# A change to a kernel

A Trainium2 kernel in Tile for eight cores. Each change is traced through the code before it is run; then its result is given, and at the end why.

## The inputs

From the reference program:

~~~python
kernel_name = 'mk_prb_d1_jaxref_r4_38bd3c'
_drawn_inputs = setup_float32
def setup_float32(seed: int=0):
    np.random.seed(seed)
    _w = jnp.asarray
    def _L0_attn_setup():
        import jax, jax.numpy as jnp
        import numpy as np
        K_FACTOR = 0.5
        key = jax.random.key(0)
        k1, k2, k3, k4 = jax.random.split(key, 4)
        B, S, H, I = (1, 512, 1024, 2752)
        x = jax.random.normal(k1, (B, S, H), dtype=jnp.float32)
        w_gate = jax.random.normal(k2, (I, H), dtype=jnp.float32) * 0.02
        w_up = jax.random.normal(k3, (I, H), dtype=jnp.float32) * 0.02
        w_down = jax.random.normal(k4, (H, I), dtype=jnp.float32) * 0.02
        return {'x': x, 'w_gate': w_gate, 'w_up': w_up, 'w_down': w_down}
    _L0_attn_in = _L0_attn_setup()
    def _L0_ffn_setup():
        import jax, jax.numpy as jnp
        import numpy as np
        HID, INT, LAT, NE, K = (1024, 2048, 512, 8, 2)
        LN_EPS = 1e-05
        def _layernorm(x, gamma, beta):
            mu = jnp.mean(x, axis=-1, keepdims=True)
            var = jnp.var(x, axis=-1, keepdims=True)
            return (x - mu) * jax.lax.rsqrt(var + LN_EPS) * gamma + beta
        key = jax.random.key(0)
        ks = jax.random.split(key, 8)
        s = lambda d: 1.0 / np.sqrt(d)
        return {'hidden_states': jax.random.normal(ks[0], (4, 512, HID), jnp.float32), 'gate_w': jax.random.normal(ks[1], (HID, NE), jnp.float32) * s(HID), 'up_w': jax.random.normal(ks[2], (HID, INT), jnp.float32) * s(HID), 'down_w': jax.random.normal(ks[3], (INT, HID), jnp.float32) * s(INT), 'fc1_w': jax.random.normal(ks[4], (HID, LAT), jnp.float32) * s(HID), 'fc2_w': jax.random.normal(ks[5], (LAT, HID), jnp.float32) * s(LAT), 'expert_w': jax.random.normal(ks[6], (LAT, LAT), jnp.float32), 'ln_gamma': jnp.ones((HID,), jnp.float32), 'ln_beta': jnp.zeros((HID,), jnp.float32)}
    _L0_ffn_in = _L0_ffn_setup()
    _d = {'L0_attn_x': _L0_attn_in['x'], 'L0_attn_w_gate': _L0_attn_in['w_gate'], 'L0_attn_w_up': _L0_attn_in['w_up'], 'L0_attn_w_down': _L0_attn_in['w_down'], 'L0_ffn_gate_w': _L0_ffn_in['gate_w'], 'L0_ffn_up_w': _L0_ffn_in['up_w'], 'L0_ffn_down_w': _L0_ffn_in['down_w'], 'L0_ffn_fc1_w': _L0_ffn_in['fc1_w'], 'L0_ffn_fc2_w': _L0_ffn_in['fc2_w'], 'L0_ffn_expert_w': _L0_ffn_in['expert_w'], 'L0_ffn_ln_gamma': _L0_ffn_in['ln_gamma'], 'L0_ffn_ln_beta': _L0_ffn_in['ln_beta']}
    _x0 = _d['L0_attn_x']
    _d['L0_attn_x'] = jax.random.normal(jax.random.fold_in(jax.random.key(0), 1), (4, 512, 1024), dtype=_x0.dtype)
    del _x0
    return _d
def setup_float32(seed=0):
    import zlib
    import numpy as np
    out = dict(_drawn_inputs(seed))
    spreads = {'L0_ffn_ln_gamma': (1.0, 0.2), 'L0_ffn_ln_beta': (0.0, 0.1)}
    factors = {}
    for name, (base, spread) in spreads.items():
        noise = np.random.default_rng([zlib.crc32(name.encode()), seed]).standard_normal(out[name].shape)
        drawn = base * np.exp(spread * noise) if base else spread * noise
        out[name] = jnp.asarray(drawn.astype(out[name].dtype))
    for name, factor in factors.items():
        out[name] = (out[name] * factor).astype(out[name].dtype)
    return out
def setup_inputs():
    return {k: jnp.asarray(v).astype(jnp.bfloat16) for k, v in setup_float32(0).items()}
~~~

## The kernel

This version passes the check below.

~~~python
from concourse import mybir
import concourse.bass as bass
from concourse.libnrt import PhysicalAddress, get_dma_mask_from_physical, logical_to_physical_core_id
AF = mybir.ActivationFunctionType
ALU = mybir.AluOpType
BF = mybir.dt.bfloat16
F32 = mybir.dt.float32
I16 = mybir.dt.int16
KB = 1024
I_DIM = 2752
NCH = 22
KEEP0 = 1376
FIRST, SECOND = 1, 0
PARTS = (
    (FIRST, 0, 512, 0),
    (FIRST, 512, 512, 1),
    (SECOND, 0, 256, 2),
    (SECOND, 256, 256, 3),
    (SECOND, 512, 256, 4),
    (SECOND, 768, 128, 5),
    (SECOND, 896, 128, 5),
)
STORES = (
    (FIRST, 0, 512),
    (FIRST, 512, 512),
    (SECOND, 0, 256),
    (SECOND, 256, 256),
    (SECOND, 512, 256),
    (SECOND, 768, 256),
)
NCHUNKS = [(0, 256), (256, 256), (512, 512), (1024, 512), (1536, 512), (2048, 512), (2560, 192)]
GP = [(0, 256), (256, 256), (512, 512), (1024, 512), (1536, 512), (2048, 512), (2560, 192)]
DP = [(0, 8), (8, 15), (15, 22)]
UP = [(0, 256), (256, 512), (768, 512), (1280, 512), (1792, 512), (2304, 448)]
NWARM = 41
GROUPS = [list(range(8))]
def input_shard_spec():
    a8 = ("core_a", "core_b", "hbm")
    return {
        "L0_attn_x": (("core_a", "core_b"), "hbm", None),
        "L0_attn_w_gate": (None, a8),
        "L0_attn_w_up": (None, a8),
        "L0_attn_w_down": (a8, None),
        "L0_ffn_fc1_w": (a8, None),
    }
def kernel(tc, ins, outs):
    nc = tc.nc
    x_d = ins["L0_attn_x"][0, :, :].rearrange("(t p) h -> p t h", p=128)
    with tc.sbuf_pool(name="arena", bufs=1) as ar, tc.sbuf_pool(name="small", bufs=1) as sm, tc.psum_pool(
        name="mm", bufs=8
    ) as pm, tc.manual_schedule():
        gT = ar.tile([128, 8, I_DIM + 8], BF, name="gT", offset=0)
        dT = ar.tile([128, 8, NCH, 128], BF, name="dT", offset=0)
        uT = ar.tile([128, 8, I_DIM], BF, name="uT", offset=44 * KB)
        fin = ar.tile([128, 2, 8, 1024], BF, name="fin", offset=44 * KB)
        y = ar.tile([128, 2, 1024], F32, name="y", offset=76 * KB)
        xb = ar.tile([128, 2, 1024], BF, name="xb", offset=84 * KB)
        upw = ar.tile([128, 8, 2048], BF, name="upw", offset=88 * KB)
        dnw = ar.tile([128, 16, 1024], BF, name="dnw", offset=88 * KB)
        fold = ar.tile([128, 8, 512], BF, name="fold", offset=56 * KB)
        fold_r = ar.tile([128, 512], BF, name="fold_r", offset=64 * KB)
        fc2 = ar.tile([128, 4, 1024], BF, name="fc2", offset=48 * KB)
        sfd = ar.tile([128, 2 * NCH + 5, 128], BF, name="sfd", offset=128 * KB)
        sT = sfd[:, 0 : 2 * NCH, :].rearrange("p (t c) f -> p t c f", t=2)
        f_T = sfd[:, 2 * NCH : 2 * NCH + 4, :]
        S0 = 128 * KB + 256 * (2 * NCH + 5)
        W5 = 5632
        AB = 2 * I_DIM
        s_f = ar.tile([128, NCH * 128 + 640], BF, name="s1", offset=S0 + W5)
        s_t = [ar.tile([128, NCH * 128], BF, name="s0", offset=S0), s_f]
        rl = ar.tile([128, 2, 512], BF, name="rl", offset=S0 + 1 * W5)
        S0 += 1280
        ab = [ar.tile([128, I_DIM], BF, name="ab%d" % t, offset=S0 + 2 * W5 + t * AB) for t in range(2)]
        pT = ar.tile([128, NCH, 256], BF, name="pT", offset=S0 + 2 * W5 + 2 * AB)
        junk = [ar.tile([128, I_DIM], BF, name="junk%d" % t, offset=S0 + 4 * W5 + (2 + t) * AB) for t in range(2)]
        gam = ar.tile([128, 1024], BF, name="gam", offset=124 * KB)
        bet = ar.tile([128, 1024], BF, name="bet", offset=126 * KB)
        g_T = ar.tile([128, I_DIM], BF, name="g_T", offset=S0 + 4 * W5 + 3 * AB)
        u_T = ar.tile([128, I_DIM], BF, name="u_T", offset=S0 + 4 * W5 + 4 * AB)
        d_T = ar.tile([128, NCH, 128], BF, name="d_T", offset=S0 + 4 * W5 + 4 * AB)
        R0 = S0 + 5 * W5 + 4 * AB
        xT = ar.tile([128, 8, 256], BF, name="xT", offset=R0)
        hT = ar.tile([128, 16, 256], BF, name="hT", offset=R0 + 4 * KB)
        exw = ar.tile([128, 4, 512], BF, name="exw", offset=R0 + 12 * KB)
        eo = ar.tile([128, 4, 256], BF, name="eo", offset=R0 + 12 * KB)
        x1 = ar.tile([128, 2, 1024], BF, name="x1", offset=120 * KB)
        xn = ar.tile([128, 2, 1024], BF, name="xn", offset=S0 + 2 * W5 + AB)
        idn = sm.tile([128, 128], BF, name="idn")
        ones = sm.tile([128, 128], BF, name="ones")
        G0 = S0 + 4 * W5 + 2 * AB
        diag = ar.tile([128, 128], BF, name="diag", offset=G0)
        thrB = [ar.tile([128, 128], BF, name="thrB%d" % t, offset=G0 + 256 * (t + 1)) for t in range(2)]
        mhalf = sm.tile([128, 1], F32, name="mhalf")
        st = sm.tile([128, 2, 2, 6], F32, name="st")
        mv = sm.tile([128, 2, 2], F32, name="mv")
        rstd = sm.tile([128, 2], F32, name="rstd")
        lg = sm.tile([128, 2, 8], F32, name="lg")
        t8 = sm.tile([128, 2, 8], F32, name="t8")
        rw = sm.tile([128, 2], F32, name="rw")
        cand = sm.tile([128, 1], F32, name="cand")
        cnt = sm.tile([128, 1], F32, name="cnt")
        okb = sm.tile([128, 1], F32, name="okb")
        eps = sm.tile([128, 1], F32, name="eps")
        nb = sm.tile([128, 1], F32, name="nb")
        asum = sm.tile([128, 1], F32, name="asum")
        q = sm.tile([128, 1], F32, name="q")
        scr = sm.tile([128, 16], BF, name="scr")
        thr = [sm.tile([128, 1], I16, name="thr%d" % t) for t in range(2)]
        def after(first, load):
            tc.add_manual_dep(
                load.ins,
                first.ins.name,
                mybir.DependencyInfo(mybir.DependencyClass.Sync, mybir.DependencyReason.DATA),
                reason="behind the exchange",
            )
        upw_d = ins["L0_ffn_up_w"][:, :].rearrange("(c p) f -> p c f", p=128)
        def upw_load(lo, n):
            return nc.sync.dma_start(out=upw[:, :, lo : lo + n], in_=upw_d[:, :, lo : lo + n])
        for t in range(2):
            for h in range(2):
                nc.sync.dma_start(out=x1[:, t, 512 * h : 512 * h + 512], in_=x_d[:, t, 512 * h : 512 * h + 512])
        upw_load(0, 256)
        upw_load(256, 256)
        upw_load(512, 512)
        nc.sync.dma_start_transpose(out=g_T[:, None, :], in_=ins["L0_attn_w_gate"][:, :])
        upw_load(1024, 256)
        upw_load(1280, 256)
        def mm_tile():
            return pm.tile([128, 512], F32, name="mmp")
        def tr_tile():
            return pm.tile([128, 8, 128], BF, name="mmp")
        nc.gpsimd.memset(ones[:], 1.0)
        nc.gpsimd.memset(idn[:], 0.0)
        nc.gpsimd.affine_select(
            out=idn[:], in_=idn[:], pattern=[[-1, 128]], compare_op=ALU.not_equal, fill=1.0, base=0, channel_multiplier=1
        )
        nc.gpsimd.memset(mhalf[:], -0.5)
        nc.gpsimd.memset(pT[0:64, 21, :], 0.0)
        nc.vector.memset(eps[:], 1e-5)
        nc.vector.memset(cand[:], 16384.0)
        nc.vector.memset(nb[:], 0.5 - 16384.0)
        def bn(src, t, c):
            nc.vector.bn_stats(out=st[:, t, c, :], in_=src[:, t, 512 * c : 512 * c + 512])
        def ln_scale(t, act=False):
            nc.vector.bn_aggr(out=mv[:, t, :], in_=st[:, t, :, :])
            r = rstd[:, t : t + 1]
            if act:
                nc.scalar.activation(out=r, in_=mv[:, t, 1:2], func=AF.Sqrt, bias=eps[:], scale=1.0)
                if t == 0:
                    bn(x1, 1, 0)
                nc.vector.reciprocal(r, r)
            else:
                nc.gpsimd.tensor_scalar(out=r, in0=mv[:, t, 1:2], scalar1=1e-5, scalar2=None, op0=ALU.add)
                nc.gpsimd.tensor_tensor(out=r, in0=r, in1=mhalf[:], op=ALU.pow)
        def ln_norm(dst, src, t, lo=0, hi=1024, op1=ALU.mult):
            nc.vector.tensor_scalar(
                out=dst[:, t, lo:hi],
                in0=src[:, t, lo:hi],
                scalar1=mv[:, t, 0:1],
                scalar2=rstd[:, t : t + 1],
                op0=ALU.subtract,
                op1=op1,
            )
        warm = mm_tile()
        for i in range(NWARM):
            nc.tensor.matmul(warm[:, 0:128], lhsT=ones[:], rhs=ones[:], start=(i == 0), stop=(i == NWARM - 1))
        def x_transpose(t, h):
            tp = tr_tile()
            for c in range(4):
                k = 128 * (4 * h + c)
                nc.tensor.transpose(tp[:, c, :], xn[:, t, k : k + 128], idn[:])
            ev = nc.vector.tensor_copy if h else nc.scalar.copy
            ev(out=xT[:, 4 * h : 4 * h + 4, 128 * t : 128 * t + 128], in_=tp[:, 0:4, :])
        bn(x1, 0, 0)
        bn(x1, 0, 1)
        ln_scale(0, True)
        ln_norm(xn, x1, 0, 0, 512)
        ln_norm(xn, x1, 0, 512, 1024)
        bn(x1, 1, 1)
        for h in range(2):
            x_transpose(0, h)
        ln_scale(1, True)
        ln_norm(xn, x1, 1, 0, 512)
        ln_norm(xn, x1, 1, 512, 1024)
        def gcast(cc, k, dst, src, o, n):
            inc = cc.remote_dma_broadcast_einops(
                dst[:, :, o : o + n], src[:, o : o + n], remote_sem=cc.sems[k], repeat="R p f -> S p R f"
            )
            cc.wait_inc(cc.sems[k], inc, acquire=[dst[:, :, o : o + n]])
        with tc.collective(replica_groups=GROUPS, shared_outs=[gT[:, :, 0:I_DIM]], sems=len(GP)) as cc:
            for i, (o, n) in enumerate(GP):
                gcast(cc, i, gT, g_T, o, n)
        g_in = nc.gpsimd.tensor_copy(out=scr[:, 0:11], in_=gT[:, 0, 0:I_DIM:256])
        def up_mm(ps, j, b, lo, n):
            i = 2 * j + b
            for c in range(8):
                nc.tensor.matmul(
                    ps[:, 256 * b + lo : 256 * b + lo + n],
                    lhsT=upw[:, c, 128 * i : 128 * i + 128],
                    rhs=xT[:, c, lo : lo + n],
                    start=(c == 0),
                    stop=(c == 7),
                )
        def up_out(ps, j):
            a = nc.scalar.activation(out=rl[:, j % 2, :], in_=ps[:], func=AF.Relu)
            nc.vector.tensor_tensor(
                out=hT[:, 2 * j : 2 * j + 2, :].rearrange("p a b -> p (a b)"), in0=ps[:], in1=rl[:, j % 2, :], op=ALU.mult
            )
            return a
        early = [mm_tile() for j in range(2)]
        for lo in range(0, 256, 128):
            for j in range(2):
                for b in range(2):
                    if (lo, j, b) == (0, 1, 1):
                        x_transpose(1, 0)
                        x_transpose(1, 1)
                    up_mm(early[j], j, b, lo, 128)
        for j in range(2):
            up_out(early[j], j)
        for j in range(2, 8):
            ps = mm_tile()
            for b in range(2):
                up_mm(ps, j, b, 0, 256)
            a = up_out(ps, j)
            if j == 2:
                after(a, upw_load(1536, 256))
                upw_load(1792, 256)
                nc.sync.dma_start(
                    out=gT[:, :, I_DIM : I_DIM + 8], in_=ins["L0_ffn_gate_w"][:, :].rearrange("(c p) f -> p c f", p=128)
                )
        def proj(t, w, o, n):
            ps = mm_tile()
            for c in range(8):
                nc.tensor.matmul(
                    ps[:, 0:n],
                    lhsT=xT[:, c, 128 * t : 128 * t + 128],
                    rhs=w[:, c, o : o + n],
                    start=(c == 0),
                    stop=(c == 7),
                )
            return ps
        def gate(t, k):
            o, n = NCHUNKS[k]
            ps = proj(t, gT, o, n if n > 192 else 200)
            if n == 192:
                nc.vector.tensor_copy(out=lg[:, t, :], in_=ps[:, 192:200])
            for lo, m, at in ((0, n, o),) if n > 192 else ((0, 128, o), (64, 128, o + 128)):
                a = nc.scalar.activation(out=s_t[t][:, at : at + m], in_=ps[:, lo : lo + m], func=AF.Silu)
            for at, m, to in ((o, n, o),) if n > 192 else ((o, 128, o), (o + 192, 64, o + 128)):
                nc.vector.tensor_scalar(
                    out=ab[t][:, to : to + m].bitcast(I16),
                    in0=s_t[t][:, at : at + m].bitcast(I16),
                    scalar1=0x7FFF,
                    scalar2=None,
                    op0=ALU.bitwise_and,
                )
            return a
        def d_search(t):
            bit = 16384
            while bit >= 1:
                nc.vector.tensor_scalar(
                    out=junk[0][:].bitcast(I16),
                    in0=ab[t][:].bitcast(I16),
                    scalar1=cand[:],
                    scalar2=None,
                    op0=ALU.is_lt,
                    op1=ALU.add,
                    accum_out=cnt[:],
                )
                nc.vector.tensor_scalar(
                    out=okb[:], in0=cnt[:], scalar1=float(KEEP0), scalar2=float(bit), op0=ALU.is_le, op1=ALU.mult
                )
                last = bit == 1
                nc.vector.scalar_tensor_tensor(
                    out=thr[t][:] if last else cand[:],
                    in0=okb[:],
                    scalar=-1.0 if last else -bit / 2.0,
                    in1=cand[:],
                    op0=ALU.add,
                    op1=ALU.add,
                )
                bit //= 2
                yield
        def a_search(t):
            bit = 16384
            while bit >= 1:
                nc.scalar.activation(
                    out=junk[1][:], in_=ab[t][:].bitcast(I16), func=AF.Sign, bias=nb[:], scale=1.0, accum_out=asum[:]
                )
                nc.scalar.activation(out=q[:], in_=asum[:], func=AF.Sign, bias=1.0, scale=1.0)
                if bit > 1:
                    nc.scalar.activation(out=nb[:], in_=q[:], func=AF.Identity, bias=nb[:], scale=-bit / 2.0)
                bit //= 2
                yield
        ds, as_ = d_search(FIRST), a_search(SECOND)
        def dstep(n=1):
            for _ in range(n):
                next(ds, None)
        def astep(n=1):
            for _ in range(n):
                next(as_, None)
        for k in range(3):
            sent = gate(SECOND, k)
            gate(FIRST, k)
        for k in range(3, 7):
            gate(SECOND, k)
        astep()
        gate(FIRST, 3)
        astep()
        gate(FIRST, 4)
        gate(FIRST, 5)
        gate(FIRST, 6)
        def after_u(load):
            after(u_in, load)
        dnw_d = ins["L0_ffn_down_w"][:, :].rearrange("(c p) f -> p c f", p=128)
        def dnw_load(i):
            return nc.sync.dma_start(out=dnw[:, 4 * i : 4 * i + 4, :], in_=dnw_d[:, 4 * i : 4 * i + 4, :])
        after(sent, dnw_load(0))
        after(g_in, nc.sync.dma_start_transpose(out=u_T[:, None, :], in_=ins["L0_attn_w_up"][:, :]))
        nc.sync.dma_start(out=exw[:], in_=ins["L0_ffn_expert_w"][:, :].rearrange("(c p) f -> p c f", p=128))
        nc.sync.dma_start(out=s_f[:, 2816:3328], in_=ins["L0_ffn_fc1_w"][:, :])
        nc.sync.dma_start(out=s_f[:, 3328:3456], in_=ins["L0_attn_w_down"][:, 2624:2752])
        with tc.collective(replica_groups=GROUPS, shared_outs=[uT[:]], sems=len(UP)) as cc:
            for i, (o, n) in enumerate(UP):
                gcast(cc, i, uT, u_T, o, n)
        u_in = nc.gpsimd.tensor_copy(out=scr[:, 0:6], in_=uT[:, 0, 200:I_DIM:500])
        for jj in range(11):
            ps = mm_tile()
            for b in range(2):
                i = 2 * jj + b
                col = 128 * i if i < 21 else I_DIM - 128
                for c in range(8):
                    nc.tensor.matmul(
                        ps[:, 256 * b : 256 * b + 256],
                        lhsT=uT[:, c, col : col + 128],
                        rhs=xT[:, c, :],
                        start=(c == 0),
                        stop=(c == 7),
                    )
            if jj < 10:
                ev = nc.scalar.copy(out=pT[:, 2 * jj : 2 * jj + 2, :].rearrange("p a b -> p (a b)"), in_=ps[:])
                if jj == 2:
                    after(ev, dnw_load(1))
                    after_u(nc.sync.dma_start_transpose(out=sfd[:, NCH:, :], in_=s_f[:]))
                    after_u(nc.sync.dma_start_transpose(out=d_T[:, 0:21, :], in_=ins["L0_attn_w_down"][:, 0:2688]))
                    after_u(nc.sync.dma_start_transpose(out=sT[:, SECOND, :, :], in_=s_t[SECOND][:]))
                    nc.gpsimd.tensor_copy(out=d_T[:, 21, :], in_=sfd[:, 2 * NCH + 4, :])
                    for i in range(2, 4):
                        dnw_load(i)
            else:
                nc.scalar.copy(out=pT[:, 20, :], in_=ps[:, 0:256])
                u_out = nc.scalar.copy(out=pT[64:128, 21, :], in_=ps[64:128, 256:512])
            if jj % 2:
                astep()
        ps = mm_tile()
        for k in range(4):
            nc.tensor.matmul(ps[:], lhsT=f_T[:, k, :], rhs=exw[:, k, :], start=(k == 0), stop=(k == 3))
        fold_out = nc.scalar.copy(out=fold_r[:], in_=ps[:])
        with tc.collective(replica_groups=GROUPS, shared_outs=[dT[:], fold[:]], sems=len(DP) + 1) as cc:
            inc = cc.remote_dma_broadcast_einops(
                fold[:], fold_r[:], remote_sem=cc.sems[len(DP)], repeat="R p f -> S p R f"
            )
            cc.wait_inc(cc.sems[len(DP)], inc, acquire=[fold[:]])
            def latent(src, w, dst, kk, j):
                ps = mm_tile()
                for b in range(2):
                    m = 2 * j + b
                    for c in range(kk):
                        nc.tensor.matmul(
                            ps[:, 256 * b : 256 * b + 256],
                            lhsT=w[:, c, 128 * m : 128 * m + 128],
                            rhs=src[:, c, :],
                            start=(c == 0),
                            stop=(c == kk - 1),
                        )
                nc.vector.tensor_copy(out=dst[:, 2 * j : 2 * j + 2, :].rearrange("p a b -> p (a b)"), in_=ps[:])
            for load in (
                nc.sync.dma_start(out=fc2[:], in_=ins["L0_ffn_fc2_w"][:, :].rearrange("(c p) f -> p c f", p=128)),
                nc.sync.dma_start(out=gam[:], in_=ins["L0_ffn_ln_gamma"][:].partition_broadcast(128)),
                nc.sync.dma_start(out=bet[:], in_=ins["L0_ffn_ln_beta"][:].partition_broadcast(128)),
            ):
                after(fold_out, load)
            astep()
            dstep(15)
            def on_diag(t):
                nc.vector.tensor_tensor(
                    out=diag[:], in0=idn[:], in1=thr[t][:].bitcast(BF).to_broadcast([128, 128]), op=ALU.mult
                )
            on_diag(FIRST)
            for t in range(2):
                nc.vector.max(out=t8[:, t, :], in_=lg[:, t, :])
                nc.vector.tensor_tensor(out=rw[:, t : t + 1], in0=t8[:, t, 0:1], in1=t8[:, t, 1:2], op=ALU.add)
            def ffn_down(pss, t, c0, c1):
                for c in range(c0, c1):
                    for hh in range(2):
                        m = nc.tensor.matmul(
                            pss[hh][:],
                            lhsT=hT[:, c, 128 * t : 128 * t + 128],
                            rhs=dnw[:, c, 512 * hh : 512 * hh + 512],
                            start=(c == 0),
                            stop=(c == 15),
                        )
                return m
            def shared_out(pss, t):
                ev = nc.scalar.copy if t == FIRST else nc.vector.tensor_copy
                for hh in range(2):
                    ev(out=y[:, t, 512 * hh : 512 * hh + 512], in_=pss[hh][:])
            def routed(t):
                for hh in range(2):
                    ps = mm_tile()
                    for c in range(4):
                        nc.tensor.matmul(
                            ps[:],
                            lhsT=eo[:, c, 128 * t : 128 * t + 128],
                            rhs=fc2[:, c, 512 * hh : 512 * hh + 512],
                            start=(c == 0),
                            stop=(c == 3),
                        )
                    sl = slice(512 * hh, 512 * hh + 512)
                    nc.vector.scalar_tensor_tensor(
                        out=y[:, t, sl], in0=ps[:], scalar=rw[:, t : t + 1], in1=y[:, t, sl], op0=ALU.mult, op1=ALU.add
                    )
            def signed(t):
                nc.vector.tensor_tensor(
                    out=pT[:, :, 128 * t : 128 * t + 128],
                    in0=pT[:, :, 128 * t : 128 * t + 128],
                    in1=sT[:, t, :, :],
                    op=ALU.mult,
                )
                sb = sT[:, t, :, :].bitcast(I16)
                nc.vector.tensor_scalar(out=sb, in0=sb, scalar1=0x7FFF, scalar2=None, op0=ALU.bitwise_and)
            def spread(t):
                ps = mm_tile()
                nc.tensor.matmul(ps[:, 0:128], lhsT=ones[:], rhs=diag[:], start=True, stop=True)
                return ps
            def mask(t, ps):
                nc.vector.tensor_copy(out=thrB[t][:], in_=ps[:, 0:128])
                for lo, hi in ((0, 6), (6, 14), (14, 22)):
                    m = sT[:, t, lo:hi, :]
                    p = pT[:, lo:hi, 128 * t : 128 * t + 128]
                    nc.vector.tensor_tensor(
                        out=m, in0=m, in1=thrB[t][:, None, :].to_broadcast([128, hi - lo, 128]), op=ALU.is_ge
                    )
                    nc.vector.tensor_tensor(out=p, in0=p, in1=m, op=ALU.mult)
            def ln_in(t):
                bn(y, t, 0)
                bn(y, t, 1)
                ln_scale(t)
            def ln_out(t):
                nc.gpsimd.tensor_tensor(out=y[:, t, :], in0=y[:, t, :], in1=gam[:], op=ALU.mult)
                nc.gpsimd.tensor_tensor(out=y[:, t, :], in0=y[:, t, :], in1=xb[:, t, :], op=ALU.add)
            def ln_all(t):
                for a, b, op0, op1 in (
                    (mv[:, t, 0:1], gam[:], ALU.subtract, ALU.mult),
                    (rstd[:, t : t + 1], xb[:, t, :], ALU.mult, ALU.add),
                ):
                    nc.vector.scalar_tensor_tensor(
                        out=y[:, t, :], in0=y[:, t, :], scalar=a, in1=b, op0=op0, op1=op1
                    )
            signed(FIRST)
            def d_piece(i, first):
                lo, hi = DP[i]
                inc = cc.remote_dma_broadcast_einops(
                    dT[:, :, lo:hi, :].rearrange("p r c f -> p r (c f)"),
                    d_T[:, lo:hi, :].rearrange("p c f -> p (c f)"),
                    remote_sem=cc.sems[i],
                    repeat="R p f -> S p R f",
                )
                after(first, cc.last_trigger)
                cc.wait_inc(cc.sems[i], inc, acquire=[dT[:, :, lo:hi, :]])
            astep(3)
            sh = [[mm_tile() for hh in range(2)] for t in range(2)]
            m = ffn_down(sh[FIRST], FIRST, 0, 8)
            d_piece(0, fold_out)
            ffn_down(sh[SECOND], SECOND, 0, 8)
            m = ffn_down(sh[FIRST], FIRST, 8, 16)
            for i in range(1, len(DP)):
                d_piece(i, fold_out)
            for t in range(2):
                nc.gpsimd.tensor_tensor(out=xb[:, t, :], in0=bet[:], in1=x1[:, t, :], op=ALU.add)
            tps = spread(FIRST)
            signed(SECOND)
            mask(FIRST, tps)
            shared_out(sh[FIRST], FIRST)
            ffn_down(sh[SECOND], SECOND, 8, 12)
            latent(xT, fold, eo, 8, 0)
            latent(xT, fold, eo, 8, 1)
            ffn_down(sh[SECOND], SECOND, 12, 16)
            shared_out(sh[SECOND], SECOND)
            astep(15)
        routed(FIRST)
        ln_in(FIRST)
        routed(SECOND)
        ln_norm(y, y, FIRST)
        ln_out(FIRST)
        ln_in(SECOND)
        nc.vector.scalar_tensor_tensor(
            out=thr[SECOND][:], in0=q[:], scalar=0.5, in1=nb[:], op0=ALU.mult, op1=ALU.subtract
        )
        on_diag(SECOND)
        o_d = outs[0].rearrange("a b h -> (a b) h").rearrange("(r t p) h -> p t r h", t=2, p=128)
        def down(parts):
            pss = [mm_tile() for i in parts]
            both = [(c, k) for c in range(12) for k in range(len(parts))]
            rest = [(c, k) for k in range(len(parts)) for c in range(12, NCH)]
            for c, k in both + rest:
                i, ps = parts[k], pss[k]
                if (i, c) == (0, 9):
                    tps = spread(SECOND)
                    mask(SECOND, tps)
                t, lo, n, _ = PARTS[i]
                nc.tensor.matmul(
                    ps[:, 0:n],
                    lhsT=pT[:, c, 128 * t : 128 * t + 128],
                    rhs=dT[:, lo // 128 : (lo + n) // 128, c, :],
                    start=(c == 0),
                    stop=(c == NCH - 1),
                )
            for i, ps in zip(parts, pss):
                t, lo, n, _ = PARTS[i]
                sl = slice(lo, lo + n)
                nc.vector.tensor_tensor(out=fin[:, t, 0, sl], in0=ps[:, 0:n], in1=y[:, t, sl], op=ALU.add)
        with tc.collective(replica_groups=GROUPS, shared_outs=[fin[:, :, 1:8, :]], sems=len(STORES)) as cc:
            down((0, 1))
            ln_all(SECOND)
            for i in range(2, len(PARTS)):
                down((i,))
            for arm in tc.SwitchCoreId([mybir.EngineType.Pool, mybir.EngineType.SP], n=512):
                rank = arm.logical % 8
                first = arm.logical - rank
                phys = [logical_to_physical_core_id(first + r, arm.node_id_4, trn_type="TRN2") for r in range(8)]
                masks = [get_dma_mask_from_physical(p, phys[0]) for p in phys]
                if rank == 0:
                    cc.wait_entry_barrier(synchronizes=[fin[:, :, 1:8, :]])
                to = PhysicalAddress.from_phys(phys[0])
                for k, (t, lo, n) in enumerate(STORES):
                    if rank == 0:
                        sl = slice(lo, lo + n)
                        sent = sum(1 for p in PARTS if p[3] == k)
                        cc.wait_inc(
                            cc.sems[k], sent * sum(m.bit_count() for m in masks[1:]), acquire=[fin[:, t, 1:8, sl]]
                        )
                        nc.sync.dma_start(out=o_d[:, t, :, sl], in_=fin[:, t, :, sl])
                for t, lo, n, k in PARTS:
                    if rank != 0:
                        sl = slice(lo, lo + n)
                        cc.remote_dma(
                            fin[:, t, rank, sl],
                            fin[:, t, 0, sl],
                            remote_sem=cc.sems[k],
                            pid=to.pnc,
                            routing_id=to.rid,
                            dma_engine_mask=masks[rank],
                        )
~~~

## The check

Each version is built for the chip and then run in the instruction-level simulator with its race detector on. The run must end, and the outputs must be finite and agree with the reference within bounds. A version can fail by a data race, a semaphore race, a deadlock, NaN or inf, wrong values, a read of memory that it has not written, or a refusal by the build. The simulator fills memory that was never written with NaN and refuses most reads of bytes that still belong to an earlier tile. Tile gives a tile its slot at its first write; tiles of one tag take their slots in the order in which the code first writes them, while other ready work may be reordered; a deadlock over slots is found when the kernel is built.

## Change 1, to the kernel above

~~~diff
--- before.py
+++ after.py
@@ -31,7 +31,7 @@
 NCHUNKS = [(0, 256), (256, 256), (512, 512), (1024, 512), (1536, 512), (2048, 512), (2560, 192)]
 GP = [(0, 256), (256, 256), (512, 512), (1024, 512), (1536, 512), (2048, 512), (2560, 192)]
 DP = [(0, 8), (8, 15), (15, 22)]
-UP = [(0, 256), (256, 512), (768, 512), (1280, 512), (1792, 512), (2304, 448)]
+UP = [(2560, 192), (0, 256), (256, 512), (768, 512), (1280, 512), (1792, 512), (2304, 256)]
 NWARM = 41
 GROUPS = [list(range(8))]
 def input_shard_spec():
@@ -54,22 +54,24 @@
         uT = ar.tile([128, 8, I_DIM], BF, name="uT", offset=44 * KB)
         fin = ar.tile([128, 2, 8, 1024], BF, name="fin", offset=44 * KB)
         y = ar.tile([128, 2, 1024], F32, name="y", offset=76 * KB)
-        xb = ar.tile([128, 2, 1024], BF, name="xb", offset=84 * KB)
         upw = ar.tile([128, 8, 2048], BF, name="upw", offset=88 * KB)
         dnw = ar.tile([128, 16, 1024], BF, name="dnw", offset=88 * KB)
         fold = ar.tile([128, 8, 512], BF, name="fold", offset=56 * KB)
         fold_r = ar.tile([128, 512], BF, name="fold_r", offset=64 * KB)
         fc2 = ar.tile([128, 4, 1024], BF, name="fc2", offset=48 * KB)
-        sfd = ar.tile([128, 2 * NCH + 5, 128], BF, name="sfd", offset=128 * KB)
-        sT = sfd[:, 0 : 2 * NCH, :].rearrange("p (t c) f -> p t c f", t=2)
-        f_T = sfd[:, 2 * NCH : 2 * NCH + 4, :]
-        S0 = 128 * KB + 256 * (2 * NCH + 5)
+        sfd = ar.tile([128, 2 * NCH + 7, 128], BF, name="sfd", offset=128 * KB)
+        SO = (0, NCH + 1)
+        sT = [sfd[:, o : o + NCH, :] for o in SO]
+        f_T = sfd[:, 2 * NCH + 1 : 2 * NCH + 5, :]
+        S0 = 128 * KB + 256 * (2 * NCH + 7)
         W5 = 5632
         AB = 2 * I_DIM
-        s_f = ar.tile([128, NCH * 128 + 640], BF, name="s1", offset=S0 + W5)
-        s_t = [ar.tile([128, NCH * 128], BF, name="s0", offset=S0), s_f]
-        rl = ar.tile([128, 2, 512], BF, name="rl", offset=S0 + 1 * W5)
-        S0 += 1280
+        s_s = ar.tile([128, NCH * 128 + 128], BF, name="s0", offset=S0)
+        s_f = ar.tile([128, NCH * 128 + 768], BF, name="s1", offset=S0 + W5 + 256)
+        s_t = [s_s, s_f]
+        u_x = [s_s[:, 2816:2944], s_f[:, 3456:3584]]
+        rl = ar.tile([128, 2, 512], BF, name="rl", offset=S0 + W5 + 256)
+        S0 += 256 + 1536
         ab = [ar.tile([128, I_DIM], BF, name="ab%d" % t, offset=S0 + 2 * W5 + t * AB) for t in range(2)]
         pT = ar.tile([128, NCH, 256], BF, name="pT", offset=S0 + 2 * W5 + 2 * AB)
         junk = [ar.tile([128, I_DIM], BF, name="junk%d" % t, offset=S0 + 4 * W5 + (2 + t) * AB) for t in range(2)]
@@ -81,8 +83,8 @@
         R0 = S0 + 5 * W5 + 4 * AB
         xT = ar.tile([128, 8, 256], BF, name="xT", offset=R0)
         hT = ar.tile([128, 16, 256], BF, name="hT", offset=R0 + 4 * KB)
-        exw = ar.tile([128, 4, 512], BF, name="exw", offset=R0 + 12 * KB)
-        eo = ar.tile([128, 4, 256], BF, name="eo", offset=R0 + 12 * KB)
+        exw = ar.tile([128, 4, 512], BF, name="exw", offset=116 * KB)
+        eo = ar.tile([128, 4, 256], BF, name="eo", offset=84 * KB)
         x1 = ar.tile([128, 2, 1024], BF, name="x1", offset=120 * KB)
         xn = ar.tile([128, 2, 1024], BF, name="xn", offset=S0 + 2 * W5 + AB)
         idn = sm.tile([128, 128], BF, name="idn")
@@ -136,6 +138,8 @@
         )
         nc.gpsimd.memset(mhalf[:], -0.5)
         nc.gpsimd.memset(pT[0:64, 21, :], 0.0)
+        for t in range(2):
+            nc.gpsimd.memset(u_x[t][:, 0:64], 0.0)
         nc.vector.memset(eps[:], 1e-5)
         nc.vector.memset(cand[:], 16384.0)
         nc.vector.memset(nb[:], 0.5 - 16384.0)
@@ -324,32 +328,45 @@
             for i, (o, n) in enumerate(UP):
                 gcast(cc, i, uT, u_T, o, n)
         u_in = nc.gpsimd.tensor_copy(out=scr[:, 0:6], in_=uT[:, 0, 200:I_DIM:500])
-        for jj in range(11):
+        def u_rows(ps, i, at):
+            for c in range(8):
+                nc.tensor.matmul(
+                    ps[:, at : at + 256],
+                    lhsT=uT[:, c, 128 * i : 128 * i + 128],
+                    rhs=xT[:, c, :],
+                    start=(c == 0),
+                    stop=(c == 7),
+                )
+        for jj in range(-1, 10):
             ps = mm_tile()
-            for b in range(2):
-                i = 2 * jj + b
-                col = 128 * i if i < 21 else I_DIM - 128
-                for c in range(8):
-                    nc.tensor.matmul(
-                        ps[:, 256 * b : 256 * b + 256],
-                        lhsT=uT[:, c, col : col + 128],
-                        rhs=xT[:, c, :],
-                        start=(c == 0),
-                        stop=(c == 7),
-                    )
-            if jj < 10:
+            if jj < 0:
+                for t in range(2):
+                    for c in range(8):
+                        nc.tensor.matmul(
+                            ps[:, 256 + 64 * t : 320 + 64 * t],
+                            lhsT=xT[:, c, 128 * t : 128 * t + 128],
+                            rhs=uT[:, c, 2688:2752],
+                            start=(c == 0),
+                            stop=(c == 7),
+                        )
+                u_rows(ps, 20, 0)
+                for t in range(2):
+                    nc.scalar.copy(out=u_x[t][:, 64:128], in_=ps[:, 256 + 64 * t : 320 + 64 * t])
+                nc.scalar.copy(out=pT[:, 20, :], in_=ps[:, 0:256])
+            else:
+                u_rows(ps, 2 * jj, 0)
+                u_rows(ps, 2 * jj + 1, 256)
                 ev = nc.scalar.copy(out=pT[:, 2 * jj : 2 * jj + 2, :].rearrange("p a b -> p (a b)"), in_=ps[:])
                 if jj == 2:
                     after(ev, dnw_load(1))
-                    after_u(nc.sync.dma_start_transpose(out=sfd[:, NCH:, :], in_=s_f[:]))
+                    after_u(nc.sync.dma_start_transpose(out=sfd[:, NCH + 1 :, :], in_=s_f[:]))
                     after_u(nc.sync.dma_start_transpose(out=d_T[:, 0:21, :], in_=ins["L0_attn_w_down"][:, 0:2688]))
-                    after_u(nc.sync.dma_start_transpose(out=sT[:, SECOND, :, :], in_=s_t[SECOND][:]))
-                    nc.gpsimd.tensor_copy(out=d_T[:, 21, :], in_=sfd[:, 2 * NCH + 4, :])
+                    after_u(nc.sync.dma_start_transpose(out=sfd[:, 0 : NCH + 1, :], in_=s_s[:]))
+                    nc.gpsimd.tensor_copy(out=d_T[:, 21, :], in_=sfd[:, 2 * NCH + 5, :])
+                    for t, c in ((FIRST, 2 * NCH + 6), (SECOND, NCH)):
+                        nc.gpsimd.tensor_copy(out=pT[64:128, 21, 128 * t : 128 * t + 128], in_=sfd[64:128, c, :])
                     for i in range(2, 4):
                         dnw_load(i)
-            else:
-                nc.scalar.copy(out=pT[:, 20, :], in_=ps[:, 0:256])
-                u_out = nc.scalar.copy(out=pT[64:128, 21, :], in_=ps[64:128, 256:512])
             if jj % 2:
                 astep()
         ps = mm_tile()
@@ -424,10 +441,10 @@
                 nc.vector.tensor_tensor(
                     out=pT[:, :, 128 * t : 128 * t + 128],
                     in0=pT[:, :, 128 * t : 128 * t + 128],
-                    in1=sT[:, t, :, :],
+                    in1=sT[t],
                     op=ALU.mult,
                 )
-                sb = sT[:, t, :, :].bitcast(I16)
+                sb = sT[t].bitcast(I16)
                 nc.vector.tensor_scalar(out=sb, in0=sb, scalar1=0x7FFF, scalar2=None, op0=ALU.bitwise_and)
             def spread(t):
                 ps = mm_tile()
@@ -436,7 +453,7 @@
             def mask(t, ps):
                 nc.vector.tensor_copy(out=thrB[t][:], in_=ps[:, 0:128])
                 for lo, hi in ((0, 6), (6, 14), (14, 22)):
-                    m = sT[:, t, lo:hi, :]
+                    m = sT[t][:, lo:hi, :]
                     p = pT[:, lo:hi, 128 * t : 128 * t + 128]
                     nc.vector.tensor_tensor(
                         out=m, in0=m, in1=thrB[t][:, None, :].to_broadcast([128, hi - lo, 128]), op=ALU.is_ge
@@ -448,11 +465,11 @@
                 ln_scale(t)
             def ln_out(t):
                 nc.gpsimd.tensor_tensor(out=y[:, t, :], in0=y[:, t, :], in1=gam[:], op=ALU.mult)
-                nc.gpsimd.tensor_tensor(out=y[:, t, :], in0=y[:, t, :], in1=xb[:, t, :], op=ALU.add)
+                nc.gpsimd.tensor_tensor(out=y[:, t, :], in0=y[:, t, :], in1=x1[:, t, :], op=ALU.add)
             def ln_all(t):
                 for a, b, op0, op1 in (
                     (mv[:, t, 0:1], gam[:], ALU.subtract, ALU.mult),
-                    (rstd[:, t : t + 1], xb[:, t, :], ALU.mult, ALU.add),
+                    (rstd[:, t : t + 1], x1[:, t, :], ALU.mult, ALU.add),
                 ):
                     nc.vector.scalar_tensor_tensor(
                         out=y[:, t, :], in0=y[:, t, :], scalar=a, in1=b, op0=op0, op1=op1
@@ -477,7 +494,7 @@
             for i in range(1, len(DP)):
                 d_piece(i, fold_out)
             for t in range(2):
-                nc.gpsimd.tensor_tensor(out=xb[:, t, :], in0=bet[:], in1=x1[:, t, :], op=ALU.add)
+                nc.gpsimd.tensor_tensor(out=x1[:, t, :], in0=bet[:], in1=x1[:, t, :], op=ALU.add)
             tps = spread(FIRST)
             signed(SECOND)
             mask(FIRST, tps)
~~~

### Trace

1. The diff, hunk by hunk.
   - `UP`: seven pieces, the 192-column tail first.
   - Arena top: `xb` removed; `sfd` has 51 blocks; `sT` becomes a list of slices; `s_s` is 2944 wide and `s_f` 3584 wide; `u_x` names their last 128 columns; `rl` and `S0` shift.
   - `exw` moves to 116 KB and `eo` to 84 KB.
   - Two gpsimd memsets of `u_x[t][:, 0:64]` are added.
   - The up loop now runs -1..9. Its first trip computes the last 64 features token-major into one PSUM bank, plus block 20. The transposes cover one more block, and two gpsimd copies fill `pT[64:128, 21]`.
   - `signed`, `mask`: `sT[t]`.
   - `ln_out`, `ln_all` and the bias add: `x1` in place of `xb`.

2. Pieces of `UP`. 192+256+4·512+256 = 2752, with starts 2560, 0, 256, 768, 1280, 1792 and 2304, so every column is sent once. `sems=len(UP)` gives 7, one semaphore per piece through `cc.sems[k]`. Closed.

3. Arena addresses.
   - `sfd`: 51·256 = 13056 bytes, 131072..144128.
   - `s_s`: 5888 bytes, to 150016. `s_f`: 7168 bytes, to 157184.
   - `S0` becomes 145920, so `ab[0]` starts at 145920+11264 = 157184, exactly at the end of `s_f`. `ab[1]` runs 162688..168192.
   - `pT` runs 168192..179456, `junk[0]` to 184960, and `junk[1]`/`g_T` to 190464. `u_T` and `d_T` start at 190464; `d_T` ends at 196096 = `R0`.
   - `xT` ends at 200192 and `hT` at 208384.
   Before the change the top was `exw`, ending at 211456. The arena shrinks by 3072 bytes, so space is not the fault.

4. Transposed blocks. `s_f` has 3584/128 = 28 blocks, into `sfd[:, 23:51]`. Gate blocks land at 23..44, fc1 (columns 2816..3327) at 45..48 = `f_T`, the down tail (3328..3455) at 49 = 2·NCH+5, and `u_x[1]` (3456..3583) at 50 = 2·NCH+6. `s_s` has 23 blocks, into 0..22, with `u_x[0]` at 22 = NCH. `SO = (0, 23)` matches SECOND=0 and FIRST=1. All indices agree.

5. Is every byte of `u_x` written before the transposes read it? Columns 0..63 are written by the memsets, and 64..127 by `nc.scalar.copy(out=u_x[t][:, 64:128], ...)` at jj = -1. The transposes are issued at jj = 2. After transposition the live features sit on partitions 64..127, where the gpsimd copies take them with equal source and destination partitions. `pT[0:64, 21]` is zeroed by its own memset. Complete.

6. PSUM on trip -1. One bank holds columns 256..319 (t=0), 320..383 (t=1) and 0..255 (block 20). The Trainium skill's PSUM page says that a starting matmul clears the written-bits of the whole bank in its quadrants while leaving the data. Each eight-matmul group ends before the next starts, so no open sum loses its bits. Shapes: `xT` slice [128,128] against `uT` [128,64] gives [128 tokens, 64]. The engines reading afterwards are ScalarE copies, legal from PSUM. Sound.

7. Do the early memsets collide with `rl`? `rl` covers 150016..152064. The `s_f` memset covers 150016+6912 = 156928..157056, and the `s_s` one 149760..149888. Neither byte range meets `rl`, so the zeros survive. The tile `s_f` as a whole is, however, first written before `rl`, which lies inside it, and written again after. By bytes nothing is lost; the printed lines do not show whether overlapping placed tiles may alternate like this.

8. `eo` at 84 KB: 2048 bytes, 86016..88064, inside the end of `uT` (45056..89088). `latent` writes it in the third collective, after all reads of `uT` in the loop. `y` ends at 84 KB. `xb` is no longer there. No overlap in time.

9. `exw` at 116 KB: 4·512·2 = 4096 bytes, 118784..122880. `x1` starts at 122880, so no collision there. `upw` covers 90112..122880 and its last reads, the `up_mm` calls, precede the load in the code.

10. What else lives at 116..120 KB? `dnw` is `[128, 16, 1024]` at 88 KB, 2048 bytes per chunk. Chunks 14 and 15 are 90112+28672 = 118784..122880: exactly `exw`. When are they written?
   - `after(sent, dnw_load(0))`: chunks 0..3, 88..96 KB. This is the first write of `dnw`.
   - `nc.sync.dma_start(out=exw[:], ...)`: writes 116..120 KB.
   - At jj = 2, `dnw_load(1)` writes chunks 4..7; then `for i in range(2, 4): dnw_load(i)` writes chunks 8..11 and 12..15, bytes 104..120 KB.
   - After the loop: `nc.tensor.matmul(ps[:], lhsT=f_T[:, k, :], rhs=exw[:, k, :], ...)`.

11. Could an order save the read? In the code the write by `dnw_load(3)` stands before the `exw` read. A dependency between them would make the matmul follow the load. Nothing reloads `exw`, and no line holds `dnw_load(3)` behind `fold_out`; only `fc2`, `gam`, `bet` and the pieces of `d_T` are held so. In the old layout `exw` was above `hT`, clear of `dnw`. So the fold matmul reads `exw` from bytes that `dnw` filled: `exw[:, 0:2]` sees chunk 14 and `exw[:, 2:4]` sees chunk 15.

12. Form of the failure. The bytes hold another tile's data at the read, which the check refuses. Were the read let through, the fold would use down weights scaled by 1/sqrt(2048) in place of unit-scale expert weights, and the routed term would be wrong. A third form is a slot cycle: `exw` is first written while `dnw` is live (chunks 0..3 loaded, read much later), and `rl` while `s_f` is live. The printed lines do not show placed tiles waiting for releases.

13. Remaining places. The bias add writes `x1` in place, elementwise and same shape, after `bn` and `ln_norm` have read it; `ln_out` and `ln_all` read it afterwards. The gpsimd copies read SBUF only. `signed` and `mask` take the same 22 blocks as before. These hold.

14. Ranking. The overlap of `exw` with `dnw` chunks 14..15 is certain in the code's own order. The forecast is a refused read of `exw` holding `dnw` data at the fold matmul, with wrong values as the next form and a slot deadlock after that.

Verdict before the run: it reads memory that it has not written, or goes out of bounds (chance of passing: 4 in 100).

### Result

The version deadlocked.

~~~text
concourse.bass_interp.DeadlockException: Deadlock detected!
Tile rl_118 (needed by I-343, InstActivation from kernel.py::209) is waiting for a slot of tag 'offset=150016 bytes=2048 bufs=1 align_bytes=32' of pool 'arena' (bufs=1); live tiles on the bytes of that tag's free slots: s1_117.
If tiles on the same bytes must be live at the same time, give one of them other bytes, for example with offset= or a larger ring window.
Core 0, ins I-344, InstTensorTensor from kernel.py::210 deadlocked waiting for instruction I-343, InstActivation from kernel.py::209 to complete in instruction I-344
Core 0, ins I-345, InstActivation from kernel.py::209 deadlocked waiting for instruction I-343, InstActivation from kernel.py::209 to start in instruction I-345
Core 0, ins I-346, InstTensorTensor from kernel.py::210 deadlocked waiting for instruction I-345, InstActivation from kernel.py::209 to complete in instruction I-346
Core 0, ins I-346, InstTensorTensor from kernel.py::210 deadlocked waiting for instruction I-344, InstTensorTensor from kernel.py::210 to start in instruction I-346
Core 0, ins I-364, InstActivation from kernel.py::209 deadlocked waiting for instruction I-344, InstTensorTensor from kernel.py::210 to complete in instruction I-364
Core 0, ins I-364, InstActivation from kernel.py::209 deadlocked waiting for instruction I-343, InstActivation from kernel.py::209 to complete in instruction I-364
Core 0, ins I-365, InstTensorTensor from kernel.py::210 deadlocked waiting for instruction I-346, InstTensorTensor from kernel.py::210 to start in instruction I-365
Core 0, ins I-366, InstDMACopy from kernel.py::120 deadlocked waiting 
~~~

## Trying a fix

The message, cut at its end, has `rl_118` waiting at 150016 for `s1_117`. The change's early `nc.gpsimd.memset(u_x[t][:, 0:64], 0.0)` gives `s_f` its slot before `up_out` first writes `rl`. `s_f` is released only after its transpose, which waits on the later up exchange. Step 7 met this but left it open. `exw` repeats the slip: loaded after `dnw_load(0)`, it needs bytes of live `dnw` (step 10). Zeros must follow `rl`; after the gates suffices. `exw` needs bytes idle until the fold: 124..128 KB, since `gam` and `bet` wait for `fold_out`, and the old place would lengthen the arena. The new `UP` also leaves piece 2304..2559 unread by `u_in`, so `after_u` no longer covers it; a step of 256 does.

~~~diff
--- before.py
+++ after.py
@@ -84,5 +84,5 @@
         xT = ar.tile([128, 8, 256], BF, name="xT", offset=R0)
         hT = ar.tile([128, 16, 256], BF, name="hT", offset=R0 + 4 * KB)
-        exw = ar.tile([128, 4, 512], BF, name="exw", offset=116 * KB)
+        exw = ar.tile([128, 4, 512], BF, name="exw", offset=124 * KB)
         eo = ar.tile([128, 4, 256], BF, name="eo", offset=84 * KB)
         x1 = ar.tile([128, 2, 1024], BF, name="x1", offset=120 * KB)
@@ -139,6 +139,4 @@
         nc.gpsimd.memset(mhalf[:], -0.5)
         nc.gpsimd.memset(pT[0:64, 21, :], 0.0)
-        for t in range(2):
-            nc.gpsimd.memset(u_x[t][:, 0:64], 0.0)
         nc.vector.memset(eps[:], 1e-5)
         nc.vector.memset(cand[:], 16384.0)
@@ -315,4 +313,6 @@
         gate(FIRST, 5)
         gate(FIRST, 6)
+        for t in range(2):
+            nc.gpsimd.memset(u_x[t][:, 0:64], 0.0)
         def after_u(load):
             after(u_in, load)
@@ -328,5 +328,5 @@
             for i, (o, n) in enumerate(UP):
                 gcast(cc, i, uT, u_T, o, n)
-        u_in = nc.gpsimd.tensor_copy(out=scr[:, 0:6], in_=uT[:, 0, 200:I_DIM:500])
+        u_in = nc.gpsimd.tensor_copy(out=scr[:, 0:11], in_=uT[:, 0, 0:I_DIM:256])
         def u_rows(ps, i, at):
             for c in range(8):
~~~

The gates now write `s_f` first, after `rl`, as in the passing version, and the zeros still precede the transposes. `exw` takes 126976..131072, between `x1` and `sfd`, and its last read precedes the loads of `gam` and `bet`; the arena top stays 208384. Column steps of 256 touch all seven pieces. The remaining risk is a fault in the token-major tail, which the deadlock would have hidden; its indices agree, so a pass is likelier. Chance of passing: 80 in 100.

The patched version passed the check.

The run confirms that the patched version builds and agrees with the reference; it was not run on a chip. The patch cures the deadlock and keeps the aim of the change. It gives up only the early zeroing and the 116 KB place of `exw`. The moves of `exw` and the wider read in `u_in` were not run alone, so neither is proven necessary. The wider read restores a wait on the piece at 2304.

## Why change 1 failed

The rule that decides the case is that a tile takes its slot at its first write and keeps it until its last access, over its whole byte range. The stated check gives the first half, and the message, by calling the tile live, bears out the second. Before the change the first write of `s_f` was a Silu in `gate(FIRST, 0)`, after the last use of `rl`. With the early memset `s_f` is live first, and its later Silu writes stand behind the `rl` activation in ScalarE's in-order queue: `rl` waits for `s_f` to be released, and `s_f` cannot be released before `rl` is written.

On a chip. The build stops while the instructions are being ordered, so no program exists and nothing reaches a chip.

The trace in hindsight. Step 7 had the pair and showed that the zeroed bytes lie clear of `rl`, but it left open whether the two tiles may alternate. They may not: the slot of `s_f` was not free. Step 12 named the slot cycle, for both pairs, but only as a third form, and step 14 kept it last. The check states that a slot is given at first write, so listing first write and last access of both tiles was enough.

Step 11 is false: `exw` and `dnw` are separate tiles, so the later one waits and does not read the other's data. The first two forms in step 12 and the forecast of step 14 rest on that step and fall with it. `exw` would have waited for `dnw`, whose last reads in `ffn_down` follow the fold matmul on TensorE, which itself needs `exw`. That is likely a second deadlock, not run alone; the patched version avoids it by giving `exw` other bytes.

Step 2 checked that the pieces of `UP` cover every column, but not that `u_in` still reads from each piece.

To carry over. When a change adds an early write to any slice of a tile placed on shared bytes, or moves a tile onto such bytes, list the first write and last access of every tile on those bytes. If another tile's first write falls between them and the first tile's later accesses depend on it or, as under this kernel's `tc.manual_schedule()`, queue behind it, the build deadlocks even where the written bytes are disjoint.
